# A change to a kernel

A Trainium2 kernel in raw Bass. Each change is traced through the code before it is run; then its result is given, and at the end why.

## The inputs

From the reference program:

~~~python
kernel_name = 'mk_adaln_attn_ffn_d4_seqx_r8_a2a9c1'
~~~

The reference program's inputs, by name, type and shape:

~~~text
x: float32 [4, 256, 256]
fside_BxSxS_0: float32 [4, 256, 256]
cond_512: float32 [4, 64]
L0_cond_w: float32 [256]
L0_cond_u: float32 [256]
L0_attn_w_qkv: float32 [256, 768]
L0_attn_b_qkv: float32 [768]
L0_attn_w_out: float32 [256, 256]
L0_attn_b_out: float32 [256]
L0_cond2_w: float32 [256]
L0_cond2_u: float32 [256]
L0_ffn_gate_w: float32 [16, 256]
L0_ffn_w13: float32 [16, 352, 256]
L0_ffn_w2: float32 [16, 256, 176]
L0_ffn_sw13: float32 [704, 256]
L0_ffn_sw2: float32 [256, 352]
L1_cond_w: float32 [256]
L1_cond_u: float32 [256]
L1_attn_key: float32 [2, 256, 256]
L1_attn_value: float32 [2, 256, 256]
L1_attn_Wqkv: float32 [768, 256]
L1_attn_Wproj: float32 [256, 256]
L1_attn_bproj: float32 [256]
L1_cond2_w: float32 [256]
L1_cond2_u: float32 [256]
L1_ffn_router_w: float32 [8, 256]
L1_ffn_gate_w: float32 [8, 176, 256]
L1_ffn_up_w: float32 [8, 176, 256]
L1_ffn_down_w: float32 [8, 256, 176]
L2_cond_w: float32 [256]
L2_cond_u: float32 [256]
L2_attn_A: float32 [256, 64]
L2_attn_B: float32 [256, 64]
L2_attn_C_w: float32 [256, 256]
L2_attn_C_b: float32 [256]
L2_attn_D_w: float32 [256, 256]
L2_attn_D_b: float32 [256]
L2_attn_log_delta: float32 [256]
L2_cond2_w: float32 [256]
L2_cond2_u: float32 [256]
L2_ffn_w_gate: float32 [1024, 256]
L2_ffn_w_up: float32 [1024, 256]
L2_ffn_w_down: float32 [256, 1024]
L2_ffn_ln_weight: float32 [1024]
L3_cond_w: float32 [256]
L3_cond_u: float32 [256]
L3_attn_Wq: float32 [256, 512]
L3_attn_Wk: float32 [256, 256]
L3_attn_Wv: float32 [256, 256]
L3_attn_Wo: float32 [512, 256]
L3_cond2_w: float32 [256]
L3_cond2_u: float32 [256]
L3_ffn_Wg: float32 [8, 256, 256]
L3_ffn_Wu: float32 [8, 256, 256]
L3_ffn_Wd: float32 [8, 256, 256]
L3_ffn_Ga: float32 [2, 256, 64]
L3_ffn_Gb: float32 [2, 64, 256]
L3_ffn_Ua: float32 [2, 256, 64]
L3_ffn_Ub: float32 [2, 64, 256]
L3_ffn_Da: float32 [2, 256, 64]
L3_ffn_Db: float32 [2, 64, 256]
L3_ffn_Wr: float32 [256, 8]
L3_ffn_temperature: float32 [1]
~~~

## The kernel

This version passes the check below. Parts that the changes do not touch are left out, as marked.

~~~python
from contextlib import ExitStack
import numpy as np
import concourse.bass as bass
from concourse import mybir
F32 = mybir.dt.float32
F32R = mybir.dt.float32r
BF16 = mybir.dt.bfloat16
ALU = mybir.AluOpType
ACT = mybir.ActivationFunctionType
AX = mybir.AxisListType
P = 128
B, T, C = 4, 256, 256
N = B * T
KC = C // P
HALF = N // 2
HEADS, SLOT = 16, 32
GROUPS = HEADS * SLOT // P
# ... lines 18 to 26 left out
ATTN_COLS = 2 * GROUPS * P + C
# ... lines 28 to 34 left out
def build(nc, io, out):
    ctx = ExitStack()
    with ctx:
# ... lines 38 to 41 left out
        banks = ctx.enter_context(nc.psum_tensor("bank", [P, 8, 512], F32))
        bank = [banks[:, i, :] for i in range(8)]
# ... lines 44 to 71 left out
        turn_bias = sb("turn_bias", [P, 2, GROUPS])
# ... lines 73 to 77 left out
        sum_rows = sb("sum_rows", [P, GROUPS, P])
        sum_pick = sb("sum_pick", [P, GROUPS, P])
        slot_one = sb("slot_one", [P, 1])
        v_sb = sb("v_sb", [P, 2, HEADS * SLOT])
# ... lines 82 to 109 left out
        sum_cols = sb("sum_cols", [P, GROUPS, SLOT])
        route = prob_mem[:, 0:7 * TILES * 16].rearrange("p (i c) -> p i c", i=7)
        qk = c_rows[:, :, :].rearrange("p a (b t) -> p (a b) t", t=T)
# ... lines 113 to 180 left out
        def den_dve(dve, o, e=None):
            n, b = UNITS[o]
            tok = slice(b * T, b * T + T)
# ... lines 184 to 304 left out
        def setup_pool(pool):
# ... lines 306 to 329 left out
            for g in range(GROUPS):
                pool.memset(sum_cols[:, g, g::GROUPS], 1.0).then_inc(const_p, 1)
                split = sum_rows[:, g, :].rearrange("p (j d) -> p j d", d=SLOT)
                pool.affine_select(out=split, in_=split, compare_op=ALU.not_equal, fill=1.0, base=-g,
                                   pattern=[[-SLOT, P // SLOT], [0, SLOT]], channel_multiplier=1).then_inc(const_p, 1)
                split = sum_pick[:, g, g::GROUPS].rearrange("p (j i) -> p j i", j=P // SLOT)
                pool.affine_select(out=split, in_=split, compare_op=ALU.not_equal, fill=1.0, base=-16,
                                   pattern=[[-SLOT, P // SLOT], [0, SLOT // GROUPS]], channel_multiplier=1).then_inc(const_p, 1)
# ... lines 338 to 340 left out
            for b in range(1, B):
                tok = slice(b * T, b * T + T)
# ... lines 343 to 374 left out
        def setup_act(act):
# ... lines 376 to 388 left out
            for half in range(2):
                tok = slice(half * HALF, half * HALF + HALF)
# ... lines 391 to 404 left out
        def values_act(act, b):
            tok = slice(b * T, b * T + T)
            act.activation(side[:, :, tok], side[:, :, tok], ACT.Identity, scale=gscale[:, 0, b:b + 1]).then_inc(setup_a, 1)
        def setup_dve(dve):
# ... lines 409 to 438 left out
            dve.memset(v_sb[:, :, 16::SLOT], 1.0).then_inc(slot_v, 1)
            dve.tensor_reduce(slot_one[:, :], ident[:, 16::SLOT], AX.X, ALU.add).then_inc(slot_v, 1)
# ... lines 441 to 487 left out
        n_scores = sem("n_scores")
        n_maxed = sem("n_maxed")
        n_turned = sem("n_turned")
        n_added = sem("n_added")
        n_scores_t = sem("n_scores_t")
        n_exp = sem("n_exp")
# ... lines 494 to 502 left out
        class SoftmaxAttention:
            PAIRS = (0, 2, 1, 3)
            TURN = (2, 3, 0, 1)
            BIAS = {"L0": 2 * GROUPS, "L1": 2 * GROUPS + KC}
            def __init__(self, name, gate, units, x_ready, x_value, first, causal):
                self.name, self.gate, self.units = name, gate, units
                self.x_ready, self.x_value = x_ready, x_value
                self.first, self.causal = first, causal
                self.W = 384 if causal else 512
                self.p_t = [prob_mem[:, 4 * self.W * i:4 * self.W * i + 4 * self.W].rearrange("p (j k) -> p j k", j=4) for i in range(2)]
                self.keys = ((0, 0, 0), (1, P if causal else 0, T))
                self.queries = ((0, 0, P if causal else T), (1, P if causal else T, T))
                self.maxes = act_s[:, 0, :].rearrange("p (i h c) -> p i h c", i=2, h=2)
                self.inv = act_s[:, 1, 0:T]
                self.tanh = work[:, 2:4, :] if causal else prob_mem[:, 0:2 * N].rearrange("p (k t) -> p k t", k=KC)
            def mixed(self, b):
                return attn_t if self.causal else work[:, b, :].rearrange("p (g t) -> p g t", t=T)
            def proj_pe(self, pe, b, n):
                f = self.first + b
                if n == 0:
                    pe.wait_ge(n_gated, f + 1)
                    if b:
                        pe.wait_ge(n_maxed, 8 * f)
                if n == 2 and b:
                    pe.wait_ge(n_added, 4 * f)
                if n == 2 and b == 0 and not self.causal:
                    pe.wait_ge(F0.x_done, 4)
                if n == 3:
                    pe.wait_ge(n_copied, 4 * f + 3)
                pair, to = self.PAIRS[n], (bank[0], bank[1], bank[7], bank[7])[n]
                for g in range(2):
                    for kc in range(KC):
                        mm = pe.matmul(to[:, g * T:g * T + T], w_attn[:, kc, (pair * 2 + g) * P:(pair * 2 + g + 1) * P],
                                       self.inputs(b)[:, kc, :], start=(kc == 0), stop=(kc == KC - 1))
                mm.then_inc(n_proj, 1)
            def values_pe(self, pe, b):
                pe.wait_ge(n_added, 4 * (self.first + b) + 1)
                for tt in range(2):
                    for kc in range(KC):
                        mm = pe.matmul(bank[7][:, tt * C:tt * C + C], self.inputs(b)[:, kc, tt * P:tt * P + P],
                                       w_attn[:, kc, 2 * GROUPS * P:ATTN_COLS], start=(kc == 0), stop=(kc == KC - 1))
# ... lines 544 to 550 stand in the diff
                if p:
                    pe.wait_ge(n_maxed, 8 * f + p)
# ... lines 553 to 563 stand in the diff
                if g == 0:
                    pe.wait_ge(n_copied, 4 * f + 4)
                if g == 1:
                    pe.wait_ge(n_v_ready, f + 1)
                if g == 2 and b:
                    pe.wait_ge(n_normed, 2 * f - 1)
                if g == 3 and b:
                    if self.causal:
                        pe.wait_ge(n_x_done, f)
                    else:
                        pe.wait_ge(n_normed, 2 * f)
                if g >= 2 and b == 0:
                    pe.wait_ge(n_added, 4 * f + g)
# ... lines 577 to 592 stand in the diff
                if self.causal:
                    pe.wait_ge(n_masked, 4 * f + g + 1)
                else:
                    pe.wait_ge(n_exp, 4 * f + g + 1)
                if g == 0:
                    pe.wait_ge(n_v_ready, f + 1)
                if g % 2 == 0 and 2 * f + g // 2:
                    pe.wait_ge(n_ctx, 2 * f + g // 2)
                p = self.p_t[g % 2]
                for k, q0, at in self.keys:
                    for j in range(4):
                        v0 = (4 * g + j) * SLOT
                        mm = pe.matmul(bank[6][SLOT * j:SLOT * j + SLOT, g % 2 * T + q0:g % 2 * T + T], v_sb[:, k, v0:v0 + SLOT],
                                       p[:, j, at:at + T - q0], start=(k == 0), stop=(k == 1), tile_position=(0, SLOT * j))
                mm.then_inc(n_mixed, 1)
            def sums_pe(self, pe, b):
                f = self.first + b
                pe.wait_ge(n_ctx, 2 * f + 2)
                pe.wait_ge(n_added, 4 * f + 6 if b + 1 < B else 4 * f + 4)
                for g in range(GROUPS):
                    mm = pe.matmul(bank[7][:, 0:T], sum_pick[:, g, :], self.mixed(b)[:, g, :], start=(g == 0), stop=(g == GROUPS - 1))
                mm.then_inc(n_sums, 1)
            def spread_bank(self, b, half):
                return bank[6] if half and b + 1 == B else bank[7]
            def spread_pe(self, pe, b, half):
                f = self.first + b
                pe.wait_ge(n_inv, f + 1)
                if half and b + 1 < B:
                    pe.wait_ge(n_added, 4 * f + 7)
                for g in range(2):
                    mm = pe.matmul(self.spread_bank(b, half)[:, g * T:g * T + T], sum_rows[:, 2 * half + g, :], self.inv, start=True, stop=True)
                mm.then_inc(n_spread, 1)
            def out_at(self, b, m):
                return bank[7][:, m * T:m * T + T]
            def out_pe(self, pe, b):
# ... lines 628 to 630 left out
                for m in range(KC):
                    for ch in range(GROUPS):
                        mm = pe.matmul(self.out_at(b, m), w_out[:, ch, m * P:m * P + P], attn_t[:, ch, :],
                                       start=(ch == 0), stop=(ch == GROUPS - 1))
                mm.then_inc(n_out, 1)
            def tanh_act(self, act):
                if not self.causal:
                    for half in range(2):
                        act.wait_ge(self.x_ready, self.x_value + 2 * half)
                        tok = slice(half * HALF, half * HALF + HALF)
                        act.activation(self.tanh[:, :, tok], x[:, :, tok], ACT.Tanh, scale=0.5).then_inc(n_tanh, 1)
                    act.preload_act_table_set("natural_log_exp_and_others")
            def inputs(self, b):
                return hb if self.causal else G[:, G_SLOT[self.gate], :, b * T:b * T + T]
            def heads_act(self, act, b, n):
                if self.causal:
                    return
                f, pair = self.first + b, self.PAIRS[n]
                act.wait_ge(n_proj, 4 * f + n + 1)
                if n < 2 and b:
                    act.wait_ge(n_scores_t, 4 * f - 2)
                if n >= 2 and b:
                    act.wait_ge(n_scores_t, 4 * f)
                src, dst = (bank[0], bank[1], bank[7], bank[7])[n], qk[:, pair * 2:pair * 2 + 2, :]
# ... lines 655 to 659 left out
            def exp_act(self, act, b, g):
                i = 4 * (self.first + b) + g
                act.wait_ge(n_scores_t, i + 1)
                if i >= 2:
                    act.wait_ge(n_mixed, i - 1)
                act.activation(self.p_t[g % 2], banks[:, 2:6, 0:self.W], ACT.Exp).then_inc(n_exp, 1)
            def ctx_act(self, act, b, half):
                f = self.first + b
                act.wait_ge(n_mixed, 4 * f + 2 * half + 2)
                if half == 0 and b and self.causal:
# ... lines 670 to 691 left out
            def gate_dve(self, dve, b):
                g = G[:, G_SLOT[self.gate], :, b * T:b * T + T]
                dve.wait_ge(n_tanh, self.first // 2 + b // 2 + 1)
                dve.wait_ge(g_done, UNITS.index((self.gate, b)) + 1)
                if self.causal and b:
                    dve.wait_ge(n_vproj, b)
                dve.scalar_tensor_tensor(out=hb[:, :, :] if self.causal else g, in0=self.tanh[:, :, b * T:b * T + T], scalar=1.0,
                                         in1=g, op0=ALU.add, op1=ALU.mult).then_inc(n_gated, 1)
            def values_dve(self, dve, b):
                f = self.first + b
                dve.wait_ge(n_vproj, f + 1)
                if f:
                    dve.wait_ge(n_mixed, 4 * f)
                dst = v_sb[:, :, :].rearrange("p t (h s) -> p t h s", s=SLOT)[:, :, :, 0:16]
                src = bank[7].rearrange("p (t h e) -> p t h e", t=2, e=16)
                if self.causal:
                    for tt in range(2):
                        v = dve.tensor_tensor(dst[:, tt], src[:, tt], bias_v[:, :].rearrange("p (h e) -> p h e", e=16), ALU.add)
                else:
                    for tt in range(2):
                        v = dve.tensor_copy(dst[:, tt], src[:, tt])
                v.then_inc(n_v_ready, 1)
            def rope_dve(self, dve, b, n):
                if not self.causal:
# ... lines 716 to 718 left out
                if b:
                    dve.wait_ge(n_scores_t, 4 * b - 2 if n < 2 else 4 * b)
                src = (bank[0], bank[1], bank[7], bank[7])[n]
                for g in range(2):
                    r = dve.scalar_tensor_tensor(out=qk[:, 2 * pair + g, :], in0=src[:, g * T:g * T + T],
# ... lines 724 to 726 left out
            def turn_weights_pool(self, pool):
                pool.wait_ge(attn_w["L0"], 16)
                w = [w_attn[:, kc, 0:2 * GROUPS * P].rearrange("p (h s) -> p h s", s=SLOT) for kc in range(KC)]
# ... lines 730 to 738 left out
            def tables_dve(self, dve):
# ... lines 740 to 744 left out
                rows = ([0] * 21 + [16] * 8 + [0] * 3, [0] * 17 + [21] * 4 + [0] * 4 + [21] * 4 + [0] * 3)
                sines = work[:, 1, 0:2 * T].rearrange("p (i t) -> p i t", i=2)
                dve.wait_ge(slot_v, 3)
                dve.stream_shuffle(turn_rows[:, 0:1], slot_one[:, :], rows[0]).then_inc(n_tab, 1)
                for i in range(2):
                    dve.stream_shuffle(turn_bias[:, i, :], bias_attn[:, i * GROUPS:i * GROUPS + GROUPS], bias[i]).then_inc(n_tab, 1)
# ... lines 751 to 753 left out
                dve.stream_shuffle(turn_rows[:, 1:2], turn_rows[:, 0:1], rows[1]).then_inc(n_tab, 1)
# ... lines 755 to 761 left out
            def max_dve(self, dve, b, p):
                f, g = self.first + b, p // 2
                dve.wait_ge(n_scores, 8 * f + p + 1)
# ... lines 765 to 767 left out
                to = self.maxes[:, g % 2, :, SLOT * j + 16:SLOT * j + 64:SLOT]
                if self.causal:
                    for q, at, keys in self.queries:
                        r = dve.tensor_reduce(to[:, q, :], banks[:, 0:2, at:at + keys], AX.X, ALU.max, negate=True)
# ... lines 772 to 775 left out
            def add_dve(self, dve, b, g):
                dve.wait_ge(n_turned, 4 * (self.first + b) + g + 1)
                q = qk[:, g, :]
                dve.tensor_tensor(q, bank[7][:, 0:T], q, ALU.add).then_inc(n_added, 1)
            def inv_dve(self, dve, b):
                dve.wait_ge(n_sums, self.first + b + 1)
                dve.reciprocal(self.inv, bank[7][:, 0:T]).then_inc(n_inv, 1)
            def norm_dve(self, dve, b, half):
                dve.wait_ge(n_spread, 2 * (self.first + b) + half + 1)
                m = self.mixed(b)[:, 2 * half:2 * half + 2, :]
                dve.tensor_tensor(m, self.spread_bank(b, half).rearrange("p (g t) -> p g t", g=2), m, ALU.mult).then_inc(n_normed, 1)
            def tail_dve(self, dve, b):
                dve.wait_ge(n_out, self.first + b + 1)
# ... lines 789 to 793 left out
            def mask_pool(self, pool, b, g):
                if not self.causal:
                    return
                pool.wait_ge(n_exp, 4 * b + g + 1)
# ... lines 798 to 802 left out
            def pool(self, pool):
                if not self.causal:
                    pool.wait_ge(self.x_ready, self.x_value)
                    pool.memset(act_s[:, 0, :], 0.0).then_inc(n_zeroed, 1)
                for b in range(B):
                    if b:
                        self.mask_pool(pool, b - 1, 3)
                    self.mask_pool(pool, b, 0)
                    self.sum_pool(pool, b, 0)
                    self.mask_pool(pool, b, 1)
                    self.mask_pool(pool, b, 2)
                    self.sum_pool(pool, b, 1)
                    if not self.causal and b == B - 2:
                        for p in (0, 1):
                            F1.gu_pool(pool, p)
                            F1.d_pool(pool, p)
                self.mask_pool(pool, B - 1, 3)
            def sum_pool(self, pool, b, i):
                if i < len(self.units[b]):
                    sum_pool(pool, self.units[b][i])
        class CausalAttention(SoftmaxAttention):
            def pe(self, pe):
                pe.wait_ge(attn_w[self.name], 16)
                pe.wait_ge(const_p, CONSTS)
                pe.wait_ge(w_turned, 12)
                pe.wait_ge(n_zeroed, 1)
                self.proj_pe(pe, 0, 0)
                self.proj_pe(pe, 0, 1)
# ... lines 831 to 869 stand in the diff
                self.mix_pe(pe, B - 1, 3)
                self.sums_pe(pe, B - 1)
                F0.gate_pe(pe, 0, 0)
                self.spread_pe(pe, B - 1, 0)
                F0.up_pe(pe, 0, 0)
                self.spread_pe(pe, B - 1, 1)
                F0.logits_pe(pe, 0)
                self.out_pe(pe, B - 1)
            def act(self, act):
                act.wait_ge(misc_in, 16 * 3)
                self.tanh_act(act)
                for b in range(B):
                    self.units_exp_act(act, b, 0)
                    if b:
                        self.exp_act(act, b - 1, 3)
                    self.scale_act(act, b, 0, 0)
                    self.scale_act(act, b, 0, 1)
                    if b:
                        self.ctx_act(act, b - 1, 1)
                    self.exp_act(act, b, 0)
                    if b == 0:
                        act.wait_ge(n_gated, self.first + 1)
# ... lines 892 to 895 left out
                    self.scale_act(act, b, 1, 1)
                    self.ctx_act(act, b, 0)
                    self.units_exp_act(act, b, 1)
                    self.inv_act(act, b, 1)
                self.exp_act(act, B - 1, 3)
                F0.tanh_act(act, 0)
                self.ctx_act(act, B - 1, 1)
            def dve(self, dve):
                dve.wait_ge(misc_in, 16 * 3)
                dve.wait_ge(n_zeroed, 1)
                self.gate_dve(dve, 0)
                keys_dve(dve)
                self.tables_dve(dve)
                dve.wait_ge(n_tab, 11)
                self.rope_dve(dve, 0, 0)
                self.rope_dve(dve, 0, 1)
                for b in range(B):
                    self.max_dve(dve, b, 0)
                    self.rope_dve(dve, b, 2)
                    self.scan_dve(dve, b, 0, False, 0)
# ... lines 916 to 929 stand in the diff
                    self.max_dve(dve, b, 5)
# ... lines 931 to 938 stand in the diff
                    self.scan_dve(dve, b, 1, False, 1)
                    self.max_dve(dve, b, 7)
                    if b + 1 < B:
                        self.gate_dve(dve, b + 1)
                    if b:
                        self.tail_dve(dve, b - 1)
                    self.scan_dve(dve, b, 1, True, 0)
                    self.add_dve(dve, b, 3)
                    self.scan_dve(dve, b, 1, True, 1)
                    self.den_dve(dve, b, 1)
                    if b + 1 < B:
                        self.rope_dve(dve, b + 1, 0)
                        self.rope_dve(dve, b + 1, 1)
                    self.made_dve(dve, b, 1)
                F0.gate_h_dve(dve, 0)
                F0.low_h_dve(dve, 0)
                self.inv_dve(dve, B - 1)
                self.norm_dve(dve, B - 1, 0)
                self.norm_dve(dve, B - 1, 1)
                self.tail_dve(dve, B - 1)
        class OpenAttention(SoftmaxAttention):
            def pe(self, pe):
                pe.wait_ge(attn_w[self.name], 32)
                pe.wait_ge(n_zeroed, 2)
                self.proj_pe(pe, 0, 0)
                self.proj_pe(pe, 0, 1)
# ... lines 965 to 1001 stand in the diff
                self.mix_pe(pe, B - 1, 2)
                self.mix_pe(pe, B - 1, 3)
                self.sums_pe(pe, B - 1)
                self.out_pe(pe, 1, range(B - 1))
                self.spread_pe(pe, B - 1, 0)
                self.spread_pe(pe, B - 1, 1)
                self.out_pe(pe, 0, (B - 1,))
                self.out_pe(pe, 1, (B - 1,))
                self.out_pe(pe, 2, range(B))
                self.out_pe(pe, 3, range(B))
            def out_at(self, tb, m):
                return bank[2 * tb + m][:, 0:T] if tb < 2 else bank[2 * tb + 1][:, m * T:m * T + T]
            def out_pe(self, pe, tb, sources):
                if sources[0] == 0 and tb == 0:
                    pe.wait_ge(n_maxed, 8 * (self.first + B))
                if sources[-1] == B - 1:
                    pe.wait_ge(n_normed, 2 * (self.first + B) - 1 + tb // 2)
                else:
                    pe.wait_ge(n_normed, 2 * (self.first + B) - 2)
                for m in range(KC):
# ... lines 1022 to 1026 left out
            def act(self, act):
# ... lines 1028 to 1030 left out
                for b in range(B):
# ... lines 1032 to 1040 left out
                    if b == 0:
                        act.wait_ge(n_gated, self.first + B)
# ... lines 1043 to 1047 left out
                    self.ctx_act(act, b, 0)
                    self.scale_act(act, b, 1, 1)
                    self.units_exp_act(act, b, 1)
                    if b + 1 < B:
                        self.heads_act(act, b + 1, 0)
                        self.heads_act(act, b + 1, 1)
                    if b + 1 == B:
                        self.exp_act(act, b, 3)
                    self.inv_act(act, b, 1)
                    if b == B - 2:
                        for p in (0, 1):
                            F1.split_gu_act(act, p)
                            F1.split_d_act(act, p)
                self.ctx_act(act, B - 1, 1)
                F1.tanh_act(act, 0)
            def dve(self, dve):
                dve.wait_ge(n_zeroed, 2)
                for b in range(B):
                    self.max_dve(dve, b, 0)
                    self.scan_dve(dve, b, 0, False, 0)
                    if b == 0:
# ... lines 1069 to 1083 stand in the diff
                    if b:
                        self.inv_dve(dve, b - 1)
                    self.max_dve(dve, b, 5)
# ... lines 1087 to 1094 stand in the diff
                    self.max_dve(dve, b, 7)
                    self.scan_dve(dve, b, 1, False, 1)
                    self.add_dve(dve, b, 3)
                    self.scan_dve(dve, b, 1, True, 0)
                    self.scan_dve(dve, b, 1, True, 1)
                    self.den_dve(dve, b, 1)
                    self.made_dve(dve, b, 1)
                self.inv_dve(dve, B - 1)
                self.norm_dve(dve, B - 1, 0)
                self.norm_dve(dve, B - 1, 1)
                self.tail_dve(dve, 0)
                self.tail_dve(dve, 1)
                F1.gate_h_dve(dve, 0)
                self.tail_dve(dve, 2)
                F1.low_h_dve(dve, 0)
                self.tail_dve(dve, 3)
        ROPE32 = list(range(16, 32)) + list(range(16))
        c_tanh = sem("c_tanh")
        c_gated = sem("c_gated")
        c_vproj = sem("c_vproj")
# ... lines 1115 to 1129 left out
        class CappedAttention:
            PAIRS = (0, 2, 1, 3)
            WIDE = 384
            def __init__(self, gate, made, x_ready, x_value):
                self.gate, self.made = gate, made
                self.x_ready, self.x_value = x_ready, x_value
                self.qk = (qk, h.rearrange("p k (a t) -> p (k a) t", t=T))
# ... lines 1137 to 1140 left out
            def values_pe(self, pe, b):
# ... lines 1142 to 1146 left out
                for tt in range(2):
                    for kc in range(KC):
                        mm = pe.matmul(bank[4][:, tt * C:tt * C + C], hb[:, kc, tt * P:tt * P + P],
                                       w_attn[:, kc, 2 * GROUPS * P:ATTN_COLS], start=(kc == 0), stop=(kc == KC - 1))
# ... lines 1151 to 1168 left out
            def at(self, n):
                return slice(4, 6) if n == 0 else slice(2 * n - 2, 2 * n)
            def scores_pe(self, pe, b, g):
                if g in (0, 2):
                    pe.wait_ge(c_rope, 12 * b + (8 if g == 0 else 12))
                if 4 * b + g:
                    pe.wait_ge(c_cap, 4 * b + g)
                m = self.qk[b % 2]
                for k, q0, at in self.KEYS:
                    for j in range(4):
                        rows = slice(SLOT * j, SLOT * j + SLOT)
                        mm = pe.matmul(bank[j][:, at:at + T - q0], m[rows, GROUPS + g // 2, k * P:k * P + P], m[rows, g, q0:T],
                                       start=True, stop=True, tile_position=(SLOT * j, 0))
                mm.then_inc(c_scores, 1)
            def mix_pe(self, pe, b, g):
                i = 4 * b + g
                pe.wait_ge(c_masked, i + 1)
                if i:
                    pe.wait_ge(c_ctx, i)
                if g == 0:
                    pe.wait_ge(c_v_ready, b + 1)
                    if b:
                        pe.wait_ge(c_inv, b)
                p = self.p_t[i % 2]
                for k, q0, at in self.KEYS:
                    for j in range(4):
                        rows, v0 = slice(SLOT * j, SLOT * j + SLOT), b % 2 * C + (4 * (g // 2) + j) * SLOT
                        pe.matmul(bank[6][rows, q0:T], v_sb[:, k, v0:v0 + SLOT], p[:, j, at:at + T - q0],
                                  start=(k == 0), stop=(k == 1), tile_position=(0, SLOT * j))
                for k, q0, at in self.KEYS:
                    for j in range(4):
                        rows = slice(SLOT * j, SLOT * j + SLOT)
                        mm = pe.matmul(bank[7][rows, q0:T], sum_cols[:, g, :], p[:, j, at:at + T - q0],
                                       start=(g == 0 and k == 0), stop=(g == 3 and k == 1), tile_position=(0, SLOT * j))
                mm.then_inc(c_mixed, 1)
            def spread_pe(self, pe, b):
                pe.wait_ge(c_inv, b + 1)
                if b < B - 1:
                    pe.wait_ge(c_copied, 3 * (b + 1) + 3)
                else:
                    pe.wait_ge(c_x_done, b)
                for half in range(2):
                    for g in range(2):
                        mm = pe.matmul(bank[4 + half][:, g * T:g * T + T], sum_rows[:, 2 * half + g, :], self.SUM_INV,
                                       start=True, stop=True)
                    mm.then_inc(c_spread, 1)
            def out_pe(self, pe, b):
# ... lines 1216 to 1218 left out
                for m in range(KC):
                    for ch in range(GROUPS):
                        mm = pe.matmul(bank[4][:, m * T:m * T + T], w_out[:, ch, m * P:m * P + P], self.mixed[b % 2][:, ch, :],
                                       start=(ch == 0), stop=(ch == GROUPS - 1))
                mm.then_inc(c_out, 1)
            def pe(self, pe):
# ... lines 1225 to 1228 left out
                for b in range(B):
                    self.scores_pe(pe, b, 0)
                    if b:
                        self.mix_pe(pe, b - 1, 3)
                    self.scores_pe(pe, b, 1)
                    if b:
                        self.spread_pe(pe, b - 1)
# ... lines 1236 to 1240 left out
                    self.mix_pe(pe, b, 0)
                    self.scores_pe(pe, b, 2)
                    if b + 1 < B:
                        self.heads_pe(pe, b + 1, 1)
                    self.mix_pe(pe, b, 1)
                    self.scores_pe(pe, b, 3)
                    if b + 1 < B:
                        self.heads_pe(pe, b + 1, 2)
                    self.mix_pe(pe, b, 2)
                self.mix_pe(pe, B - 1, 3)
                self.spread_pe(pe, B - 1)
# ... lines 1252 to 1258 left out
            def heads_act(self, act, b, n):
# ... lines 1260 to 1263 left out
                act.activation(self.qk[b % 2][:, self.at(n), :], src.rearrange("p (g t) -> p g t", g=2), ACT.Copy)\
# ... lines 1265 to 1318 left out
            def values_dve(self, dve, b):
                dve.wait_ge(c_vproj, b + 1)
                if b >= 2:
                    dve.wait_ge(c_mixed, 4 * (b - 1))
                dve.tensor_copy(v_sb[:, :, b % 2 * C:b % 2 * C + C], bank[4].rearrange("p (t c) -> p t c", t=2)).then_inc(c_v_ready, 1)
            def rope_dve(self, dve, b, n):
                at = 12 * b + 4 * n
                dst = self.qk[b % 2][:, self.at(n), :]
# ... lines 1327 to 1351 left out
            def dve(self, dve):
                self.gate_dve(dve, 0)
                self.values_dve(dve, 0)
                for n in range(3):
                    self.rope_dve(dve, 0, n)
                for b in range(B):
# ... lines 1358 to 1364 left out
                    if b + 1 < B:
                        self.values_dve(dve, b + 1)
# ... lines 1367 to 1384 left out
            def pool(self, pool):
                for b in range(B):
                    for g in range(GROUPS):
# ... lines 1388 to 1424 left out
        class Experts:
            PERIOD = 10
            def __init__(self, name, gate, order, plain, experts, rows, units, unit_from, x_ready, x_value, route_at, sources, before, k):
                self.before = before
                self.name, self.gate, self.order, self.plain, self.E, self.rows = name, gate, order, plain, experts, rows
# ... lines 1430 to 1444 left out
                first = c_rows[:, 0, :].rearrange("p (k t) -> p k t", k=KC) if name == "L3" else h[:, :, 0:HALF]
                self.h = (first, h[:, :, HALF:N])
# ... lines 1447 to 1450 left out
            def pieces(self, p):
                r0 = self.order[p] * P
                return [(max(e * self.rows, r0) - r0, min((e + 1) * self.rows, r0 + P) - r0, e)
                        for e in range(self.E) if e * self.rows < r0 + P and (e + 1) * self.rows > r0]
# ... lines 1455 to 1517 left out
            def rows_pe(self, pe, p, half, n):
                tok = slice(half * HALF, half * HALF + HALF)
                for kc in range(KC):
                    w = slice((2 * n + kc) * P, (2 * n + kc) * P + P)
# ... lines 1522 to 1527 left out
            def down_pe(self, pe, p, half):
# ... lines 1529 to 1536 left out
                for m in range(KC):
                    w = slice(m * P, m * P + P)
# ... lines 1539 to 1553 left out
            def turn_pe(self, pe):
                L, E = self, self.E
                if L.plain:
                    pe.wait_ge(L.act_lo, L.count(1, 0))
                pe.wait_ge(L.r_step, L.route_steps)
                for half in range(2):
                    for tt in range(4):
                        mm = pe.transpose(bank[L.turn_banks[half]][0:E, tt * P:tt * P + P],
                                          route[:, 0, (half * 4 + tt) * E:(half * 4 + tt + 1) * E], ident[:, :])
                    mm.then_inc(L.c_turned, 1)
# ... lines 1564 to 1572 left out
            def pe(self, pe):
# ... lines 1574 to 1582 left out
                if L.plain:
# ... lines 1584 to 1587 left out
                    L.turn_pe(pe)
# ... lines 1589 to 1593 left out
                else:
                    if L.name == "L1":
                        L.turn_pe(pe)
                    L.gate_up_pe(pe, 1, 0)
                    L.gate_up_pe(pe, 1, 1)
                    if L.name == "L3":
                        L.turn_pe(pe)
# ... lines 1601 to 1817 left out
            def low_h_dve(self, dve, half):
                L, tok = self, slice(half * HALF, half * HALF + HALF)
# ... lines 1820 to 1995 left out
        C_B, D_B, LOG_DELTA, DECAY, AB = (slice(KC * i, KC * i + KC) for i in range(5))
        def mixer_pe(pe):
            pe.wait_ge(cd_w, 16)
            for half in range(2):
                tok = slice(half * HALF, half * HALF + HALF)
                pe.wait_ge(mixer_gated, half + 1)
                for m in range(KC):
                    for col, first in ((C, 4), (0, 0)):
                        if half == 0 and m and first == 0:
                            pe.wait_ge(lora_add, 10)
                        for kc in range(KC):
                            mm = pe.matmul(bank[first + 2 * m + half][:, :], w_attn[:, kc, col + m * P:col + m * P + P],
                                           h[:, kc, tok], start=(kc == 0), stop=(kc == KC - 1))
                        mm.then_inc(mixer_mm, 1)
        def mixer_act(act):
            act.wait_ge(rest_in, 16 * 4)
            for half in range(2):
                tok = slice(half * HALF, half * HALF + HALF)
# ... lines 2014 to 2026 left out
        def mixer_gate_dve(dve, half):
            tok = slice(half * HALF, half * HALF + HALF)
# ... lines 2029 to 2031 left out
        def mixer_dve(dve):
# ... lines 2033 to 2036 left out
            for half in range(2):
                tok = slice(half * HALF, half * HALF + HALF)
# ... lines 2039 to 2084 left out
        def bit_tanh_act(act, half):
            tok = slice(half * HALF, half * HALF + HALF)
            act.wait_ge(mixer_x, 2 * half + 2)
            act.activation(h[:, :, tok], x[:, :, tok], ACT.Tanh, scale=0.5).then_inc(bit_tanh, 1)
        def bit_gate_dve(dve, half):
            tok = slice(half * HALF, half * HALF + HALF)
# ... lines 2091 to 2207 left out
        def scales_pool(pool, half):
            at = slice(4 * half, 4 * half + 4)
# ... lines 2210 to 2237 left out
        def bit_dve(dve):
            def scales(half):
                at, base = slice(4 * half, 4 * half + 4), BIT_STEPS[half]
# ... lines 2241 to 2345 left out
        def _(sp):
# ... lines 2347 to 2363 left out
            for g in range(6):
                at, odd = (g // 2 * C, g % 2) if g < 4 else (g * C - 2 * C, 0)
                for kc in range(KC):
                    sp.dma_start(w_attn[:, kc, g * P:g * P + P].rearrange("p (j e) -> p j e", e=SLOT),
                                 io["L3_w_attn"][:, kc, at:at + C].rearrange("p (j r e) -> p r j e", r=2, e=SLOT)[:, odd])\
                      .then_inc(attn_w["L3"], 16)
            sp.dma_start(w_attn[:, :, 4 * C:5 * C], io["L3_w_attn"][:, :, 4 * C:5 * C]).then_inc(attn_w["L3"], 16)
            for g in range(GROUPS):
                for j in range(4):
                    to, at = SLOT * j, SLOT * (2 * (j % 2) + g % 2)
                    sp.dma_start(w_out[to:to + SLOT, g, :], io["L3_w_out"][at:at + SLOT, g // 2 * 2 + j // 2, :])\
# ... lines 2375 to 2431 left out
def padded_heads(w):
    full = np.zeros((w.shape[0], HEADS, SLOT), w.dtype)
    full[:, :, :w.shape[2]] = w
    return full.reshape(w.shape[0], HEADS * SLOT)
def expert_chunks(gate, up, down):
    rows = gate.shape[0]
    chunks = -(-rows // P)
    out = np.zeros((chunks + 1, P, 768), gate.dtype)
    for n, w in enumerate((gate, up)):
        full = np.zeros((chunks * P, C), w.dtype)
        full[:rows] = w
        out[:chunks, :, n * 256:n * 256 + 256] = full.reshape(chunks, P, KC, P).transpose(0, 3, 2, 1).reshape(chunks, P, 256)
    full = np.zeros((chunks * P, C), down.dtype)
    full[:rows] = down
    out[:chunks, :, 512:] = full.reshape(chunks, P, C)
    return out
def rope_tables():
    tab = np.zeros((SLOT, 4, T), np.float32)
    tab[:, 0] = 1.0
    for first, dims in ((0, 4), (2, 32)):
# ... lines 2452 to 2454 left out
        tab[0:half, first], tab[half:dims, first] = np.cos(angle), np.cos(angle)
        tab[0:half, first + 1], tab[half:dims, first + 1] = -np.sin(angle), np.sin(angle)
    return np.tile(tab, (P // SLOT, 1, 1))
def kernel(**inputs):
# ... lines 2459 to 2480 left out
    arrays["attn_bias"] = np.concatenate(
        [padded_heads(b0[:, :, 0]).reshape(GROUPS, P).T, padded_heads(b0[:, :, 1]).reshape(GROUPS, P).T,
# ... lines 2483 to 2520 left out
~~~

## The check

Each version is built for the chip and then run in the instruction-level simulator with its race detector on. The run must end, and the outputs must be finite and agree with the reference within bounds. A version can fail by a data race, a semaphore race, a deadlock, NaN or inf, wrong values, a read of memory that it has not written, or a refusal by the build. The simulator fills memory that was never written with NaN and refuses most reads of bytes that still belong to an earlier tile. The race detector takes semaphore waits and drains, with what follows from them, as order. Queue order serves between TensorE's matmuls and transposes, except in the row-tile case below; on another engine it does not order a compute instruction's write after an earlier compute instruction's read, whatever the distance. It also counts as data races, when nothing orders them, two engines on one PSUM bank and 32-partition quadrant, reads included; two matmuls from different row tiles of one tiling mode into one bank and quadrant; and two Pool instructions in which different Q7 cores both read or both write the same 16 partitions, the cores being counted from each operand's start partition. A wait on an engine's compute instruction covers its earlier compute instructions. Most reads of SBUF or PSUM bytes last written under another tensor's name are refused, padding included.

## Change 1, to the kernel above

~~~diff
--- before.py
+++ after.py
@@ -544,7 +544,7 @@
                 mm.then_inc(n_vproj, 1)
             def heads(self, p):
                 return ((i, (2 * p + i) // 4, slice(SLOT * ((2 * p + i) % 4), SLOT * ((2 * p + i) % 4) + SLOT)) for i in range(2))
-            def scores_pe(self, pe, b, p):
+            def scores_wait(self, pe, b, p):
                 f = self.first + b
                 if p in (0, 4):
                     pe.wait_ge(n_copied, 4 * f + p // 2 + 2)
@@ -553,11 +553,26 @@
                 if self.causal:
                     for i in range(2):
                         pe.matmul(bank[i][:, 0:384], ident_bf[:, :], negmask[:, :], start=True, stop=False)
-                for q, at, keys in self.queries:
-                    for i, g, rows in self.heads(p):
-                        mm = pe.matmul(bank[i][:, at:at + keys], qk[rows, g, q * P:q * P + P], qk[rows, GROUPS + g, 0:keys],
-                                       start=not self.causal, stop=q == 1 or not self.causal, tile_position=(rows.start, 0))
+            def scores_part(self, pe, p, part):
+                q, at, keys = self.queries[part]
+                for i, g, rows in self.heads(p):
+                    mm = pe.matmul(bank[i][:, at:at + keys], qk[rows, g, q * P:q * P + P], qk[rows, GROUPS + g, 0:keys],
+                                   start=not self.causal, stop=q == 1 or not self.causal, tile_position=(rows.start, 0))
+                return mm
+            def scores_pe(self, pe, b, p):
+                self.scores_wait(pe, b, p)
+                for part in range(2):
+                    mm = self.scores_part(pe, p, part)
                 mm.then_inc(n_scores, 1)
+            def both_pe(self, pe, b, p):
+                self.scores_t_wait(pe, b, p // 2 - 1, p % 2 == 0)
+                self.scores_wait(pe, b, p)
+                for part in range(2):
+                    mm = self.scores_part(pe, p, part)
+                    mt = self.scores_t_part(pe, p // 2 - 1, part, (0, 1) if p % 2 else (2, 3))
+                mm.then_inc(n_scores, 1)
+                if p % 2:
+                    mt.then_inc(n_scores_t, 1)
             def turn_pe(self, pe, b, g):
                 f = self.first + b
                 pe.wait_ge(n_maxed, 8 * f + 2 * g + 2)
@@ -577,16 +592,23 @@
                 for q in range(2):
                     mm = pe.transpose(bank[7][:, q * P:q * P + P], self.maxes[:, g % 2, q, :], ident[:, :])
                 mm.then_inc(n_turned, 1)
+            def scores_t_wait(self, pe, b, g, first):
+                i = 4 * (self.first + b) + g
+                if first:
+                    pe.wait_ge(n_added, i + 1)
+                    if i:
+                        pe.wait_ge(n_exp, i)
+            def scores_t_part(self, pe, g, part, heads):
+                k, q0, at = self.keys[part]
+                for j in heads:
+                    rows = slice(SLOT * j, SLOT * j + SLOT)
+                    mm = pe.matmul(bank[2 + j][:, at:at + T - q0], qk[rows, GROUPS + g, k * P:k * P + P],
+                                   qk[rows, g, q0:T], start=True, stop=True, tile_position=(SLOT * j, 0))
+                return mm
             def scores_t_pe(self, pe, b, g):
-                i = 4 * (self.first + b) + g
-                pe.wait_ge(n_added, i + 1)
-                if i:
-                    pe.wait_ge(n_exp, i)
-                for k, q0, at in self.keys:
-                    for j in range(4):
-                        rows = slice(SLOT * j, SLOT * j + SLOT)
-                        mm = pe.matmul(bank[2 + j][:, at:at + T - q0], qk[rows, GROUPS + g, k * P:k * P + P],
-                                       qk[rows, g, q0:T], start=True, stop=True, tile_position=(SLOT * j, 0))
+                self.scores_t_wait(pe, b, g, True)
+                for part in range(2):
+                    mm = self.scores_t_part(pe, g, part, range(4))
                 mm.then_inc(n_scores_t, 1)
             def mix_pe(self, pe, b, g):
                 f = self.first + b
@@ -831,39 +853,38 @@
                 for b in range(B):
                     if b:
                         self.scores_t_pe(pe, b - 1, 3)
+                    if b:
                         self.mix_pe(pe, b - 1, 2)
                     self.scores_pe(pe, b, 0)
                     self.proj_pe(pe, b, 2)
                     self.scores_pe(pe, b, 1)
                     self.proj_pe(pe, b, 3)
-                    self.scores_pe(pe, b, 2)
+                    self.turn_pe(pe, b, 0)
                     if b:
                         self.mix_pe(pe, b - 1, 3)
-                    self.turn_pe(pe, b, 0)
-                    self.scores_pe(pe, b, 3)
+                    self.both_pe(pe, b, 2)
                     self.values_pe(pe, b)
-                    self.scores_pe(pe, b, 4)
+                    self.both_pe(pe, b, 3)
                     self.turn_pe(pe, b, 1)
-                    self.scores_t_pe(pe, b, 0)
                     if b:
                         self.sums_pe(pe, b - 1)
-                    self.scores_pe(pe, b, 5)
+                    self.both_pe(pe, b, 4)
                     if b:
                         self.spread_pe(pe, b - 1, 0)
-                    self.scores_pe(pe, b, 6)
-                    self.scores_t_pe(pe, b, 1)
+                    self.both_pe(pe, b, 5)
                     self.turn_pe(pe, b, 2)
                     self.mix_pe(pe, b, 0)
                     if b:
                         self.spread_pe(pe, b - 1, 1)
-                    self.scores_pe(pe, b, 7)
-                    self.scores_t_pe(pe, b, 2)
+                    self.both_pe(pe, b, 6)
                     if b:
                         self.out_pe(pe, b - 1)
+                    self.both_pe(pe, b, 7)
+                    self.turn_pe(pe, b, 3)
                     self.mix_pe(pe, b, 1)
-                    self.turn_pe(pe, b, 3)
                     if b + 1 < B:
                         self.proj_pe(pe, b + 1, 0)
+                    if b + 1 < B:
                         self.proj_pe(pe, b + 1, 1)
                 self.scores_t_pe(pe, B - 1, 3)
                 self.mix_pe(pe, B - 1, 2)
@@ -916,14 +937,14 @@
                     self.max_dve(dve, b, 1)
                     self.scan_dve(dve, b, 0, False, 1)
                     self.rope_dve(dve, b, 3)
+                    self.add_dve(dve, b, 0)
                     self.max_dve(dve, b, 2)
-                    self.add_dve(dve, b, 0)
                     self.scan_dve(dve, b, 0, True, 0)
+                    self.values_dve(dve, b)
                     self.max_dve(dve, b, 3)
                     self.scan_dve(dve, b, 0, True, 1)
-                    self.values_dve(dve, b)
+                    self.add_dve(dve, b, 1)
                     self.max_dve(dve, b, 4)
-                    self.add_dve(dve, b, 1)
                     self.den_dve(dve, b, 0)
                     if b:
                         self.inv_dve(dve, b - 1)
@@ -931,8 +952,8 @@
                     if b:
                         self.norm_dve(dve, b - 1, 0)
                     self.made_dve(dve, b, 0)
+                    self.add_dve(dve, b, 2)
                     self.max_dve(dve, b, 6)
-                    self.add_dve(dve, b, 2)
                     self.scan_dve(dve, b, 1, False, 0)
                     if b:
                         self.norm_dve(dve, b - 1, 1)
@@ -965,37 +986,36 @@
                 for b in range(B):
                     if b:
                         self.scores_t_pe(pe, b - 1, 3)
+                    if b:
                         self.mix_pe(pe, b - 1, 2)
                     self.proj_pe(pe, b, 2)
                     self.scores_pe(pe, b, 0)
                     self.proj_pe(pe, b, 3)
                     self.scores_pe(pe, b, 1)
-                    self.scores_pe(pe, b, 2)
+                    self.turn_pe(pe, b, 0)
                     if b:
                         self.mix_pe(pe, b - 1, 3)
-                    self.turn_pe(pe, b, 0)
-                    self.scores_pe(pe, b, 3)
+                    self.both_pe(pe, b, 2)
                     self.values_pe(pe, b)
-                    self.scores_pe(pe, b, 4)
+                    self.both_pe(pe, b, 3)
                     self.turn_pe(pe, b, 1)
-                    self.scores_t_pe(pe, b, 0)
                     if b:
                         self.sums_pe(pe, b - 1)
-                    self.scores_pe(pe, b, 5)
-                    self.scores_t_pe(pe, b, 1)
-                    self.scores_pe(pe, b, 6)
+                    self.both_pe(pe, b, 4)
                     if b:
                         self.spread_pe(pe, b - 1, 0)
+                    self.both_pe(pe, b, 5)
+                    self.turn_pe(pe, b, 2)
                     self.mix_pe(pe, b, 0)
-                    self.turn_pe(pe, b, 2)
                     if b:
                         self.spread_pe(pe, b - 1, 1)
-                    self.scores_pe(pe, b, 7)
-                    self.scores_t_pe(pe, b, 2)
+                    self.both_pe(pe, b, 6)
+                    self.both_pe(pe, b, 7)
                     self.turn_pe(pe, b, 3)
                     self.mix_pe(pe, b, 1)
                     if b + 1 < B:
                         self.proj_pe(pe, b + 1, 0)
+                    if b + 1 < B:
                         self.proj_pe(pe, b + 1, 1)
                 self.scores_t_pe(pe, B - 1, 3)
                 self.out_pe(pe, 0, range(B - 1))
@@ -1069,15 +1089,15 @@
                         self.gate_dve(dve, 1)
                     self.max_dve(dve, b, 1)
                     self.scan_dve(dve, b, 0, False, 1)
+                    self.add_dve(dve, b, 0)
                     self.max_dve(dve, b, 2)
                     self.scan_dve(dve, b, 0, True, 0)
-                    self.add_dve(dve, b, 0)
+                    self.values_dve(dve, b)
                     self.max_dve(dve, b, 3)
                     self.scan_dve(dve, b, 0, True, 1)
                     if b == 0:
                         self.gate_dve(dve, 2)
                         self.gate_dve(dve, 3)
-                    self.values_dve(dve, b)
                     self.add_dve(dve, b, 1)
                     self.max_dve(dve, b, 4)
                     self.den_dve(dve, b, 0)
@@ -1087,8 +1107,8 @@
                     self.made_dve(dve, b, 0)
                     if b:
                         self.norm_dve(dve, b - 1, 0)
+                    self.add_dve(dve, b, 2)
                     self.max_dve(dve, b, 6)
-                    self.add_dve(dve, b, 2)
                     self.scan_dve(dve, b, 1, False, 0)
                     if b:
                         self.norm_dve(dve, b - 1, 1)
~~~

### Trace

**Step 1. Hunks in order.**
- H1: `scores_pe` splits into `scores_wait` and `scores_part`. The new `both_pe` interleaves scores p (banks 0, 1, `n_scores`) with half the heads of transposed scores g = p//2-1 (banks 2 to 5, `n_scores_t`).
- H2: `scores_t_pe` splits into `scores_t_wait` (`n_added`, `n_exp`) and `scores_t_part`.
- H3: causal PE order. `turn_pe(0)` precedes `mix_pe(b-1,3)`, `both_pe(2..7)` replaces six scores and three transposed calls, `out_pe` sits between both 6 and both 7, and turn 3 precedes mix 1.
- H4, H5: causal DVE. add 0, 1, 2 move before max 2, 4, 6, and `values_dve` before max 3.
- H6: open PE order, likewise. mix 0 now follows turn 2.
- H7, H8: open DVE. add 0 and add 2 move before max 2 and max 6, and `values_dve` before max 3 and the gates.

**Step 2. Row tiles and banks inside both_pe.** `heads(p)` gives rows SLOT*((2p+i)%4): p=2 gives 0, 32; p=3 gives 64, 96; p=4 gives 0, 32. Transposed heads are `(0, 1) if p % 2 else (2, 3)`, so p=2 uses rows 64, 96 into banks 4, 5, and p=3 uses rows 0, 32 into banks 2, 3. Do two row tiles meet in one bank? Within one call bank 0 has one row tile, bank 1 another, and bank 2+j always row tile j. Between calls, banks 0 and 1 change row tile (bank 0: row 0, then row 64). `pe.wait_ge(n_maxed, 8 * f + p)` stands between, and max p-1 itself waits for `n_scores`. The Trainium skill's PSUM page makes different row tiles in one bank the hazard; that semaphore closes it.

**Step 3. Accumulation groups.** Causal: the negmask matmuls open banks 0 and 1 with `start=True, stop=False`, then parts 0 and 1 add. The interleaved matmuls have `start=True` in banks 2 to 5. The PSUM page confines the clear to the output's own bank, so the open groups keep their bits. Open attention never accumulates across parts: columns 0:256 and 256:512 are each written once.

**Step 4. Counts.** `n_scores` rises once per p: `scores_pe` for 0 and 1, `both_pe` for 2 to 7, eight in all. `n_scores_t` rises at p=3, 5, 7 and in the next trip's `scores_t_pe(b-1, 3)`, four per b. Does the increment at p=3 cover heads 2, 3 issued at p=2? They are earlier on PE, and matmuls complete in program order by the TensorE page. The first half waits `n_added` i+1 and `n_exp` i; the second half has no wait, but the earlier one holds for it. b=0 causal, g=0: i=0, so the exp wait is skipped. Open b=0, g=0: i=16, and causal attention gives exactly 16 exps.

**Step 5. Which q is read.** Scores p read group p//2 raw; transposed scores read group p//2-1 after the add. For p=4: raw group 2 and added group 1. add 1 writes `qk[:, 1]` after turn 1, which PE issues after both 3, the last raw reader of group 1. Raw groups 2, 3 need `n_copied` 4f+4, waited for at p=4. No byte is changed early.

**Step 6. Causal cycle hunt, middle trip b=1 (f=1).** turn 0 needs max 0, 1 and `n_copied` 8 (rope 3); DVE has both before add 0. mix(0,3) needs exp(0,3), enabled by the first PE call of the trip. both 2 needs `n_added` 5, `n_exp` 4, `n_maxed` 10: all prior. values_pe needs `n_added` 5. DVE: max 2, then `values_dve` waits `n_mixed` 4, whose mix(0,3) is before both 2. both 3 needs max 2; max 3 follows; turn 1 needs `n_maxed` 12 and `n_v_ready` 2; add 1 follows. sums(0) needs `n_added` 6.

**Step 7. Continued.** both 4 needs add 1, max 3 and `n_exp` 5, that is exp(1,0). Is exp(1,0) held by something after max 4? Printed ACT before it: units exp, exp(0,3), two scales, `ctx_act(b-1,1)`. ctx needs mix(0,3), done. exp(1,0) needs `n_scores_t` 5, from both 3. The scale bodies are not shown; their scans for unit 0 lie before max 4. max 4, then inv(0), lets spread(0,0) go. both 5 needs only max 4. max 5, norm(0,0), made, add 2: turn 2 needs `n_maxed` 14 and `n_normed` 1, both before add 2. mix(1,0) then spread(0,1), with `n_added` 7 = add 2, which now precedes max 6. No cycle.

**Step 8. Last third.** both 6 needs `n_added` 7, `n_maxed` 14, `n_exp` 6 = exp(1,1), whose scores came from both 5; its exact ACT place is left out. max 6 and norm(0,1) precede max 7. out(0) stands before both 7; its waits are left out, but norm(0,1) needs only spread(0,1), already issued. both 7 needs max 6 alone (`n_maxed` 15). turn 3 needs max 7 and `n_x_done` 1 from tail(0), which follows out(0). Could scan(1,False,1), before max 7, want a scale that waits for mix 1? Causal ACT prints `scale_act(act, b, 1, 1)` before `ctx_act(act, b, 0)`, so mix 1 after turn 3 does no harm.

**Step 9. Open attention.** There ctx(b,0) precedes scale(b,1,1), so a scan that needs that scale waits for mix 1. DVE has max 7 before `scan_dve(b, 1, False, 1)`, and turn 3 needs max 7 and norm(b-1,1), both earlier. turn 2 needs norm(b-1,0), which is before add 2. At b=0 `n_gated` needs gates 2 and 3: they follow max 3, which both 3 supplies, and precede add 1 and max 4. Heads for b+1 wait `n_scores_t` 4f-2, met by both 5. These chains close.

**Step 10. Bank 7 and reused buffers.** Bank 7 passes rope 3/copy, turn 0, add 0, values, turn 1, add 1, sums, inv, spread, norm, turn 2, add 2, spread 1, norm, then causal out and tail, turn 3. Each writer holds a wait on the previous reader (`n_copied`, `n_added`, `n_v_ready`, `n_inv`, `n_normed`, `n_x_done`). `maxes` slot 0 is rewritten at max 4; add 0 has already waited for turn 0. Slot 1 at max 6 follows add 1. At max 0 and max 2 of the next trip, add 2 and add 3 have gone by.

**Step 11. Other moved reads.** `v_sb` is rewritten by `values_dve` only after `n_mixed` 4f, all old mixes. rope(b+1,0) overwrites groups 0, 1 after `n_scores_t` 4b+2, which follows `n_added`; so it is ordered after the adds' reads on its own engine.

**Step 12. Weighing.** No fault is found. The riskiest new access is row-tiled scores changing tiles in banks 0 and 1 amid transposed scores; the `n_maxed` wait in `scores_wait` closes it. The remaining risk is a hidden ACT order that makes both 4 or both 6 circular through `n_exp`. The forecast is a pass.

Verdict before the run: it passes the check (chance of passing: 86 in 100).

### Result

The version passed the check.

## Why change 1 passed

A near version deadlocked:

~~~text
DeadlockException: Deadlock detected!
simulate(): machine quiescent with 43 timeline(s) still parked — deadlock:
  core 0 I-2305: parked on SemWait { wait: SyncWait { sync_type: semaphore, id: 146, ant_name: Some("n_scores"), wait_mode: sem_ge_imm, wait_value: Some(3), wait_reg: None }, receive_overhead_ns: 7 }
  core 0 I-462: parked on SemWait { wait: SyncWait { sync_type: semaphore, id: 150, ant_name: Some("n_scores_t"), wait_mode: sem_ge_imm, wait_value: Some(1), wait_reg: None }, receive_overhead_ns: 8 }
[cut]
~~~

From that version to this one (the hunks that bear on the fault; 3 others are left out):

~~~diff
--- before.py
+++ after.py
@@ -938,12 +938,12 @@
                     self.scan_dve(dve, b, 0, False, 1)
                     self.rope_dve(dve, b, 3)
+                    self.add_dve(dve, b, 0)
                     self.max_dve(dve, b, 2)
-                    self.add_dve(dve, b, 0)
                     self.scan_dve(dve, b, 0, True, 0)
+                    self.values_dve(dve, b)
                     self.max_dve(dve, b, 3)
                     self.scan_dve(dve, b, 0, True, 1)
-                    self.values_dve(dve, b)
+                    self.add_dve(dve, b, 1)
                     self.max_dve(dve, b, 4)
-                    self.add_dve(dve, b, 1)
                     self.den_dve(dve, b, 0)
                     if b:
@@ -953,6 +953,6 @@
                         self.norm_dve(dve, b - 1, 0)
                     self.made_dve(dve, b, 0)
+                    self.add_dve(dve, b, 2)
                     self.max_dve(dve, b, 6)
-                    self.add_dve(dve, b, 2)
                     self.scan_dve(dve, b, 1, False, 0)
                     if b:
@@ -1090,7 +1090,8 @@
                     self.max_dve(dve, b, 1)
                     self.scan_dve(dve, b, 0, False, 1)
+                    self.add_dve(dve, b, 0)
                     self.max_dve(dve, b, 2)
                     self.scan_dve(dve, b, 0, True, 0)
-                    self.add_dve(dve, b, 0)
+                    self.values_dve(dve, b)
                     self.max_dve(dve, b, 3)
                     self.scan_dve(dve, b, 0, True, 1)
@@ -1108,6 +1108,6 @@
                     if b:
                         self.norm_dve(dve, b - 1, 0)
+                    self.add_dve(dve, b, 2)
                     self.max_dve(dve, b, 6)
-                    self.add_dve(dve, b, 2)
                     self.scan_dve(dve, b, 1, False, 0)
                     if b:
~~~

The change most easily breaks at the order of `add_dve` against `max_dve`. `both_pe(b, p)` starts with `scores_t_wait`, which for even p waits `n_added` >= i + 1, before the scores that `max_dve(b, p)` needs. So add 0 must precede max 2, add 1 max 4, and add 2 max 6. The passing DVE order has each pair that way in both attentions.

The near version has `max_dve(dve, b, 2)` before `add_dve(dve, b, 0)`. On the first trip max 2 waits `n_scores` >= 8·0 + 2 + 1 = 3, the wait printed for I-2305. PE has given 2. Its third must come from `both_pe(2)`, which waits `n_added` >= 1; `values_pe` has the same wait, and the near version's PE order of the two is not printed. add 0 is queued behind max 2, so neither moves. I-462 waits `n_scores_t` >= 1, likely the first `exp_act`; that comes only after `both_pe(3)`.

The place of `values_pe` does not decide it, since `both_pe(2)` itself needs add 0. The kernel before the change could keep max 2 first because its `scores_pe(2)` did not wait for `n_added`. The rule, that an engine parked on a wait does not reach later instructions in its queue, shows in the message.

On a chip. No chip run of this version is shown, and a pass in the simulator leaves that open.

The trace in hindsight. The forecast was right. Steps 6 and 7 decided it: step 6 puts `n_added` 5 before `both_pe(2)` and follows DVE from add 0 to max 2, and step 7 does the same for `n_added` 6 and 7. The recount agrees: `n_exp` 4, `n_maxed` 10, 12, 14. Step 12 ranks a row-tile change as the riskiest place and does not name the add-before-max order, which the near version shows is what a small reorder breaks. Steps 7 to 9 rest partly on left-out ACT and scan lines, step 6 on the unprinted increment of `n_copied`, and step 4's i = 16 on an unprinted `first`. The pass settles in the simulator the doubt about a circular wait through `n_exp`.

To carry over. When two matmul groups are merged under one set of waits, list the waits the first group newly inherits, and check that each consumer engine issues the instruction that satisfies them before the one that waits for the merged result.
